# A change to a kernel

A Trainium2 kernel in Tile. Each change is traced through the code before it is run; then its result is given, and at the end why.

## The inputs

From the reference program:

~~~python
kernel_name = 'mk_conv_seq_d2_conv_nchw128_360a70'
~~~

The reference program's inputs, by name, type and shape:

~~~text
x: float32 [32, 128, 56, 56]
L0_conv_dw_kernel: float32 [128, 1, 7, 7]
L0_conv_dw_bias: float32 [128]
L0_conv_ln_gamma: float32 [128]
L0_conv_ln_beta: float32 [128]
L0_conv_Wg: float32 [128, 8]
L0_conv_bg: float32 [8]
L0_conv_W1: float32 [8, 128, 512]
L0_conv_b1: float32 [8, 512]
L0_conv_W2: float32 [8, 512, 128]
L0_conv_b2: float32 [8, 128]
L0_conv_layer_scale: float32 [128, 1, 1]
L1_conv_conv_w: float32 [64, 128, 3, 3]
L1_conv_bn1_g: float32 [64]
L1_conv_bn1_b: float32 [64]
L1_conv_bn1_m: float32 [64]
L1_conv_bn1_v: float32 [64]
L1_conv_cg1_w: float32 [4, 64, 1, 1]
L1_conv_cg1_b: float32 [4]
L1_conv_cgbn_g: float32 [4]
L1_conv_cgbn_b: float32 [4]
L1_conv_cgbn_m: float32 [4]
L1_conv_cgbn_v: float32 [4]
L1_conv_cg2_w: float32 [64, 4, 1, 1]
L1_conv_cg2_b: float32 [64]
L1_conv_tau: float32 [8, 1, 1]
~~~

## The kernel

This version passes the check below. Parts that the changes do not touch are left out, as marked.

~~~python
from contextlib import ExitStack
import concourse.bass as bass
import concourse.tile as tile
from concourse import mybir
from concourse._compat import with_exitstack
F32 = mybir.dt.float32
I32 = mybir.dt.int32
AF = mybir.ActivationFunctionType
ALU = mybir.AluOpType
AX = mybir.AxisListType
PSUM = bass.MemoryType.PSUM
DRAM = bass.MemoryType.DRAM
C = 128
H = W = 56
RP = 59
XL = 62 * RP + 6
NQ = H * RP
INT0 = 3 * RP + 3
NT = H // 2
E = 8
FF = 512
DD = 64
KF = 29
NPIX = H * W
P8 = 8
NB = H // P8
NP = NB * NB
NCB = NB + 1
PK = P8 * (P8 + 6)
CB = 8
PITCH = 144
BIG = 1.0e30
def interior(ap, h0, nh):
    at = INT0 + h0 * RP
    return ap[:, at : at + nh * RP].rearrange("p (h w) -> p h w", w=RP)[:, :, 0:W]
# ... lines 36 to 38 left out
def conv_seq_kernel(ctx: ExitStack, tc: tile.TileContext, t: dict, out: bass.AP, dbg: dict):
    nc = tc.nc
    NI = t["xp"].shape[0]
    HI = NI // 2
    J = HI * NP
    cap = int(1.25 * (NI * NPIX) / E)
    NSLOT = E * cap
    assert NI % 4 == 0 and cap % 4 == 0
    const = ctx.enter_context(tc.tile_pool(name="const", bufs=1))
    route = ctx.enter_context(tc.tile_pool(name="route", bufs=1))
    route2 = ctx.enter_context(tc.tile_pool(name="route2", bufs=1))
    dram = ctx.enter_context(tc.tile_pool(name="dram", bufs=1, space=DRAM))
    banks = tc.tile_pool(name="psum", bufs=8, space=PSUM)
    psum = banks.__enter__()
    def bank(name):
        return psum.tile([128, 512], F32, tag="bank", name=name)
    def load(pool, name, shape, src, eng=None):
        s = pool.tile(shape, F32, name=name, tag=name)
        (eng or nc.sync).dma_start(out=s, in_=src)
        return s
    ident = load(const, "ident", [128, 128], t["ident"])
    ones = const.tile([128, 128], F32, name="ones")
    nc.vector.memset(ones, 1.0)
    eps6 = const.tile([128, 1], F32, name="eps6")
    nc.vector.memset(eps6, 1.0e-6)
    xf = dram.tile([J * 128, PITCH], F32, name="xf")
    yf = dram.tile([NSLOT + 1, C], F32, name="yf")
    xfv = xf.rearrange("(j p) c -> p j c", p=128)
# ... lines 67 to 71 left out
    with tc.tile_pool(name="a1", bufs=1) as a1, tc.tile_pool(name="a2", bufs=2) as a2, tc.tile_pool(
        name="a3", bufs=3
    ) as a3, tc.tile_pool(name="a4", bufs=4) as a4:
# ... lines 75 to 105 left out
        def block(g, y, lg, t0, n):
# ... lines 107 to 109 left out
            made = {}
# ... lines 111 to 139 left out
            def across():
                made["yT"] = []
                for i0 in range(0, n, 4):
                    ni = min(4, n - i0)
                    pt = bank("pyt")
                    for i in range(ni):
                        nc.tensor.transpose(pt[:, i * 128 : (i + 1) * 128], y[:, t0 + i0 + i, :], ident)
                    yT = a4.tile([C, 512], F32, name="yT")
                    nc.scalar.copy(yT[:, : ni * 128], pt[:, : ni * 128])
                    made["yT"].append(yT)
            if n == 16:
                def logits():
                    pq = bank("plq")
                    for k in range(4):
                        nc.tensor.matmul(
                            pq[32 * k : 32 * (k + 1), :],
                            lhsT=wg,
                            rhs=made["yT"][k],
                            start=True,
                            stop=True,
                            tile_position=(0, 32 * k),
                        )
                    lq = made["lq"] = a2.tile([128, 512], F32, name="lq")
                    nc.scalar.copy(lq, pq)
                def back():
                    pl = bank("pl")
                    for i in range(4):
                        nc.tensor.transpose(
                            pl[:, i * 128 : (i + 1) * 128], made["lq"][:, i * 128 : (i + 1) * 128], ident
                        )
                    nc.vector.tensor_tensor(
                        out=lg[:, t0 : t0 + n, :].rearrange("p (k i) e -> p i k e", i=4),
                        in0=pl.rearrange("p (i k e) -> p i k e", i=4, k=4)[:, :, :, :E],
                        in1=bgB.unsqueeze(1).unsqueeze(1).broadcast_to([128, 4, 4, E]),
                        op=ALU.add,
                    )
            else:
                def logits():
                    pl = made["pl"] = bank("pl")
                    for i in range(n):
                        nc.tensor.matmul(
                            pl[:, i * E : (i + 1) * E],
                            lhsT=made["yT"][i // 4][:, i % 4 * 128 : (i % 4 + 1) * 128],
# ... lines 183 to 186 left out
                def back():
                    nc.vector.tensor_tensor(
                        out=lg[:, t0 : t0 + n, :],
                        in0=made["pl"][:, : n * E].rearrange("p (t e) -> p t e", e=E),
                        in1=bgB.unsqueeze(1).broadcast_to([128, n, E]),
                        op=ALU.add,
                    )
            return [stats, norm, across, logits, back]
        def choose(g, lg):
            cut = slice(g * TG, (g + 1) * TG)
# ... lines 197 to 199 left out
            for r in range(2):
# ... lines 201 to 203 left out
                nc.vector.tensor_reduce(out=top, in_=lg, axis=AX.X, op=ALU.max)
# ... lines 205 to 207 left out
                nc.vector.tensor_tensor(
                    out=cand, in0=cand, in1=revi.unsqueeze(1).broadcast_to(bE), op=ALU.mult
                )
                nc.vector.tensor_reduce(out=first, in_=cand, axis=AX.X, op=ALU.max)
# ... lines 212 to 214 left out
                if r == 0:
                    nc.vector.scalar_tensor_tensor(
# ... lines 217 to 220 left out
                        op0=ALU.mult,
                        op1=ALU.add,
                    )
                tops.append(top)
                hots.append(hot)
# ... lines 226 to 230 left out
            nc.scalar.activation(e1, e1, AF.Exp)
            nc.vector.tensor_scalar(out=e1, in0=e1, scalar1=1.0, scalar2=None, op0=ALU.min)
            nc.vector.tensor_scalar(out=m1, in0=e1, scalar1=1.0, scalar2=None, op0=ALU.add)
            nc.vector.reciprocal(m1, m1)
            nc.vector.tensor_scalar(out=m1, in0=m1, scalar1=0.5, scalar2=1.0, op0=ALU.max, op1=ALU.min)
            nc.vector.tensor_copy(w1, m1)
            nc.vector.tensor_tensor(out=w2, in0=e1, in1=m1, op=ALU.mult)
            nc.vector.tensor_copy(meta[:, :, 2], firsts[0][:, cut])
            nc.scalar.dma_start(out=xfv[:, cut, C:], in_=meta)
            hot = hots[0]
            nc.vector.tensor_tensor(out=hot, in0=hot, in1=hots[1], op=ALU.add)
            nc.vector.tensor_tensor(
# ... lines 243 to 245 left out
                op=ALU.mult,
# ... lines 247 to 249 left out
        def plan(g, y):
            lg = a2.tile([128, TG, E], F32, name="lg")
            at = {}
            t0 = 0
            for b, n in enumerate(sizes):
                for i, phase in enumerate(block(g, y, lg, t0, n)):
                    at.setdefault(b * 3 // 2 + i, []).append(phase)
                t0 += n
            last = max(at)
            at[last + 1] = [lambda: choose(g, lg)]
            return at
        behind = {}
        for g in range(HI // 2):
            y = a2.tile([128, TG, C], F32, name="y")
            for k in range(NS):
                conv(g, k * CB, y)
                for phase in behind.pop(k, []):
                    phase()
            for k in sorted(behind):
                for phase in behind[k]:
                    phase()
            behind = plan(g, y)
        for k in sorted(behind):
            for phase in behind[k]:
                phase()
    banks.__exit__(None, None, None)
    psum_c = tc.tile_pool(name="psum_c", bufs=6, space=PSUM)
    psum = psum_c.__enter__()
    psum_r = tc.tile_pool(name="psum_r", bufs=2, space=PSUM)
# ... lines 279 to 281 left out
    slot1 = route2.tile([128, J], I32, name="slot1")
    slot2 = route2.tile([128, J], I32, name="slot2")
# ... lines 284 to 287 left out
    with tc.tile_pool(name="b1", bufs=1) as b1, tc.tile_pool(name="b2", bufs=2) as b2, tc.tile_pool(
        name="c1", bufs=1
    ) as c1, tc.tile_pool(name="c2", bufs=2) as c2, tc.tile_pool(name="c4", bufs=4) as c4:
        below = load(b1, "below", [128, 128], t["below"])
        order = load(b1, "order", [128, 5, 128], t["order"])
        m_row, m_col, m_below, m_block, m_half = [order[:, i, :] for i in range(5)]
        reset = load(b1, "reset", [128, J], rowbc(t["reset"], 128))
        lane = load(b1, "lane", [128, 1], t["lane"])
        iota = load(b1, "iota", [128, WV], rowbc(t["iota"], 128))
        W1 = load(c1, "W1", [C, E, FF], t["W1"].rearrange("e c f -> c e f"))
# ... lines 298 to 300 left out
        b1t = load(c1, "b1t", [C, E, FF // C], t["b1"].rearrange("(e k) p -> p e k", e=E))
        b2t = load(c1, "b2t", [128, E * C], rowbc(t["b2"].rearrange("e c -> (e c)"), 128))
        lsB = load(c1, "lsB", [C, C], rowbc(t["layer_scale"], C))
        nc.vector.tensor_tensor(
# ... lines 305 to 307 left out
            op=ALU.mult,
        )
        b2v = b2t.rearrange("p (e c) -> p e c", e=E)
        nc.vector.tensor_tensor(out=b2v, in0=b2v, in1=lsB.unsqueeze(1).broadcast_to([128, E, C]), op=ALU.mult)
        zrow = c1.tile([1, C], F32, name="zrow")
        nc.vector.memset(zrow, 0.0)
        nc.sync.dma_start(out=yf[NSLOT : NSLOT + 1, :], in_=zrow)
        blocks = b1.tile([128, U, NC], F32, name="blocks")
        for u in range(U):
            nc.vector.tensor_scalar(
                out=blocks[:, u, :], in0=iota[:, :NC], scalar1=float(-u), scalar2=None, op0=ALU.add
            )
        token = b1.tile([128, WV], F32, name="token")
        nc.vector.tensor_scalar(
            out=token, in0=iota, scalar1=-128.0, scalar2=128.0, op0=ALU.add, op1=ALU.mult
        )
        nc.vector.tensor_scalar(out=token, in0=token, scalar1=lane, scalar2=None, op0=ALU.add)
        def count(op, thr, cnt, name):
            part = b2.tile([128, E], F32, name="part", tag="part")
            for e in range(E):
                junk = b2.tile([128, J], F32, name="junk", tag="junk")
                nc.vector.tensor_scalar(
# ... lines 330 to 335 left out
                    accum_out=part[:, e : e + 1],
# ... lines 337 to 342 left out
        for k in range(1, 25):
            step = 2.0 ** -k
            trial = b2.tile([128, E], F32, name="trial")
            cnt = b2.tile([128, E], F32, name="cnt")
            nc.vector.tensor_scalar(out=trial, in0=thr, scalar1=step, scalar2=None, op0=ALU.add)
            count(ALU.is_ge, trial, cnt, "pcnt")
            nc.vector.tensor_scalar(
                out=cnt, in0=cnt, scalar1=float(cap), scalar2=step, op0=ALU.is_ge, op1=ALU.mult
# ... lines 351 to 353 left out
        count(ALU.is_gt, thr, room, "pgt")
        nc.vector.tensor_scalar(out=room, in0=room, scalar1=-1.0, scalar2=float(cap), op0=ALU.mult, op1=ALU.add)
        HJ = J // 2
        NQB = J // NB
# ... lines 358 to 361 left out
        nc.vector.memset(s1f, float(NSLOT))
        nc.vector.memset(s2f, float(NSLOT))
        def listing(e, ids):
# ... lines 365 to 368 left out
            rows = b2.tile([128, NQB], F32, name="rows")
            base = b2.tile([128, NQB], F32, name="base")
            total = b2.tile([128, 1], F32, name="total")
            bank_ = {}
            steps = []
# ... lines 374 to 380 left out
            steps.append(masks)
            def along(h):
                cut = slice(h * HJ, (h + 1) * HJ)
                bank_["t"], bank_["u"] = rbank("prt"), rbank("pru")
                nc.tensor.matmul(bank_["t"][:, :HJ], lhsT=m_row, rhs=tie[:, cut], start=True, stop=True)
                nc.tensor.matmul(bank_["u"][:, :HJ], lhsT=m_col, rhs=tie[:, cut], start=True, stop=True)
            def along2(h):
                cut = slice(h * HJ, (h + 1) * HJ)
                nc.vector.tensor_tensor_scan(
# ... lines 390 to 393 left out
                    op0=ALU.mult,
# ... lines 395 to 399 left out
            for h in range(2):
                steps.append(lambda h=h: along(h))
                steps.append(lambda h=h: along2(h))
            def sums():
                nc.vector.tensor_copy(rows, incl.rearrange("p (q c) -> p q c", c=NB)[:, :, NB - 1])
                nc.vector.tensor_reduce(out=total, in_=rows, axis=AX.X, op=ALU.add)
            def rowsums():
                pb = bank_["b"] = rbank("prb")
                nc.tensor.matmul(pb[:, :NQB], lhsT=m_block, rhs=rows, start=True, stop=True)
                nc.tensor.matmul(pb[:, 128 : 128 + NQB], lhsT=m_below, rhs=rows, start=True, stop=True)
                nc.tensor.matmul(pb[:, 256:257], lhsT=m_half, rhs=total, start=True, stop=True)
            def ranks():
                pb = bank_["b"]
                nc.vector.tensor_copy(total, pb[:, 256:257])
                nc.vector.tensor_tensor_scan(
                    out=base, data0=onesj[:, :NQB], data1=pb[:, :NQB], initial=total, op0=ALU.mult, op1=ALU.add
                )
                nc.vector.tensor_tensor(out=base, in0=pb[:, 128 : 128 + NQB], in1=base, op=ALU.add)
                rv = rank.rearrange("p (q c) -> p q c", c=NB)
                nc.vector.tensor_tensor(
                    out=rv, in0=rv, in1=base.unsqueeze(2).broadcast_to([128, NQB, NB]), op=ALU.add
                )
            def kept():
                nc.vector.scalar_tensor_tensor(
                    out=tie, in0=rank, scalar=room[:, e : e + 1], in1=tie, op0=ALU.is_lt, op1=ALU.mult
                )
                nc.vector.tensor_tensor(out=keep, in0=keep, in1=tie, op=ALU.add)
            def before():
                nc.vector.tensor_tensor_scan(
                    out=incl, data0=onesj, data1=keep, initial=0.0, op0=ALU.mult, op1=ALU.add
# ... lines 430 to 435 left out
            def starts2():
                pb = bank_["s"]
                nc.vector.tensor_scalar(
                    out=start[:, 0:1], in0=pb[:, :1], scalar1=float(e * cap - NSLOT), scalar2=None, op0=ALU.add
# ... lines 440 to 443 left out
                nc.vector.tensor_scalar(
                    out=start[:, 2:3], in0=start[:, 1:2], scalar1=-1.0, scalar2=128.0, op0=ALU.mult, op1=ALU.add
                )
                nc.vector.tensor_tensor(out=start[:, 3:4], in0=pb[:, :1], in1=start[:, 1:2], op=ALU.subtract)
                nc.vector.tensor_scalar(
                    out=start[:, 3:4], in0=start[:, 3:4], scalar1=1.0 / 128, scalar2=None, op0=ALU.mult
# ... lines 450 to 453 left out
            def shifts():
# ... lines 455 to 457 left out
                nc.vector.scalar_tensor_tensor(
                    out=v[0][:, 128:], in0=rank, scalar=start[:, 2:3], in1=keep, op0=ALU.add, op1=ALU.mult
                )
            steps += [sums, rowsums, ranks, kept, before, starts, starts2, shifts]
            def move(k):
# ... lines 463 to 466 left out
                nc.vector.tensor_tensor(out=mv, in0=a, in1=bit, op=ALU.mult)
# ... lines 468 to 472 left out
            for k in range(nbit):
                steps.append(lambda k=k: move(k))
            val = b2.tile([128, U * 128], F32, name="val")
            hot = b2.tile([128, U, NC], F32, name="hot")
            def values():
                a = v[nbit % 2]
                vl = val[:, :WV]
                nc.vector.scalar_tensor_tensor(
                    out=vl, in0=a, scalar=128.0, in1=token, op0=ALU.mult, op1=ALU.add
                )
                nc.vector.scalar_tensor_tensor(out=vl, in0=a, scalar=0.0, in1=vl, op0=ALU.is_gt, op1=ALU.mult)
# ... lines 484 to 500 left out
            steps += [values, collect, done]
            def slots(r, s):
                if r == 0:
                    nc.vector.scalar_tensor_tensor(
                        out=incl, in0=incl, scalar=start[:, 0:1], in1=keep, op0=ALU.add, op1=ALU.mult
                    )
                nc.vector.scalar_tensor_tensor(
                    out=tie, in0=firsts[r], scalar=float(E - e), in1=incl, op0=ALU.is_equal, op1=ALU.mult
# ... lines 509 to 511 left out
            return steps, late
        def fetch(e, ids, c0):
# ... lines 514 to 517 left out
            pt = bank("pxt")
            for q in range(-(-ns // 128)):
                n = min(128, ns - q * 128)
                nc.gpsimd.indirect_dma_start(
                    out=xg[:n, q, :],
                    out_offset=None,
                    in_=xf,
                    in_offset=bass.IndirectOffsetOnAxis(ap=ids[:n, c0 + q : c0 + q + 1], axis=0),
                )
                nc.tensor.transpose(pt[:, q * 128 : q * 128 + n], xg[:n, q, :C], ident[:n, :n])
            gate = c4.tile([128, 4], F32, name="gate")
            gat2 = c4.tile([128, 4], F32, name="gat2")
            for n, q in spans(ns):
                for to, i, op in ((gate, 0, ALU.is_equal), (gat2, 1, ALU.not_equal)):
                    nc.vector.scalar_tensor_tensor(
                        out=to[:n, q],
                        in0=xg[:n, q, C + 2],
                        scalar=float(E - e),
                        in1=xg[:n, q, C + i],
                        op0=op,
                        op1=ALU.mult,
                    )
                nc.vector.tensor_tensor(out=gate[:n, q], in0=gate[:n, q], in1=gat2[:n, q], op=ALU.add)
            nc.vector.tensor_copy(xT[:, :ns], pt[:, :ns])
            return ns, xT, gate
        def spans(ns):
            full = ns // 128
            return ([(128, slice(0, full))] if full else []) + (
                [(ns % 128, slice(full, full + 1))] if ns % 128 else []
            )
        def expert(e, c0, ns, xT, gate):
            hT = c2.tile([C, FF // C, 512], F32, name="hT")
            for f in range(FF // C):
                ph = bank("ph")
# ... lines 552 to 554 left out
                nc.scalar.activation(hT[:, f, :ns], ph[:, :ns], AF.Gelu, bias=b1t[:, e, f : f + 1])
            py = bank("py")
# ... lines 557 to 568 left out
            for n, q in spans(ns):
# ... lines 570 to 573 left out
                    in1=b2v[:n, e : e + 1, :].broadcast_to([n, nq, C]),
                    op=ALU.add,
                )
                nc.vector.tensor_tensor(
                    out=yo[:n, q],
                    in0=yo[:n, q],
                    in1=gate[:n, q].unsqueeze(2).broadcast_to([n, nq, C]),
                    op=ALU.mult,
                )
                at = row0 + q.start * 128
                nc.sync.dma_start(
                    out=yf[at : at + nq * n, :].rearrange("(q p) c -> p q c", p=n), in_=yo[:n, q]
                )
        def idtile():
            return b2.tile([128, NC], I32, name="ids")
        ids = idtile()
        steps, late = listing(0, ids)
        for s in steps:
            s()
        chunks = list(range(0, NC, 4))
        now = fetch(0, ids, 0)
        for e in range(E):
            todo = late
            if e + 1 < E:
                ids2 = idtile()
                steps, late = listing(e + 1, ids2)
                todo = todo + steps
            per = -(-len(todo) // (len(chunks) - 1))
            for i, c0 in enumerate(chunks):
                if i + 1 < len(chunks):
                    then = fetch(e, ids, chunks[i + 1])
                elif e + 1 < E:
                    then = fetch(e + 1, ids2, 0)
                expert(e, c0, *now)
                now = then
                for s in todo[:per]:
                    s()
                todo = todo[per:]
            if e + 1 < E:
                ids = ids2
        nc.vector.tensor_copy(slot1, s1f)
        nc.vector.tensor_copy(slot2, s2f)
    psum_r.__exit__(None, None, None)
    psum_c.__exit__(None, None, None)
# ... lines 618 to 633 stand in the diff
        nc.vector.tensor_tensor(out=shift, in0=shift, in1=scale, op=ALU.mult)
# ... lines 635 to 645 stand in the diff
    rw = load(d1, "rw", [2 * W, 4 * KF], t["rw"])
# ... lines 647 to 795 stand in the diff
            ftf = feat[:, 8 * g * W : 8 * (g + 1) * W]
            nc.tensor.matmul(pre[:, : 8 * W], lhsT=attn, rhs=ftf, start=True, stop=True)
            nc.tensor.matmul(pim[:, : 8 * W], lhsT=meanw, rhs=ftf, start=True, stop=True)
            sr = d2.tile([128, 8 * W], F32, name="sr")
# ... lines 800 to 884 stand in the diff
    ang = 2 * np.pi * (np.outer(np.arange(H), k) % H) / H
    cos, sin = np.cos(ang), np.sin(ang)
    sin[:, 0] = 0
    sin[:, KF - 1] = 0
    R = np.concatenate([cos, sin], 1)
    alpha = np.tile(np.where((k == 0) | (k == KF - 1), 1.0, 2.0), 2)
    inv = (R * alpha / H).T
    eye = np.eye(2)
    rw = np.kron(eye, R)
    rh = np.einsum("hl,ab->habl", R, eye)
    ih = np.kron(eye, inv)
    iw = np.einsum("kw,ab->kabw", inv / 2, eye)
    blk = np.kron(np.eye(16), np.ones((8, 8)))
    p = np.arange(128)
    ph, pr, ps = p // 64, p // P8 % P8, p % P8
    half, row = ph[:, None] == ph[None, :], pr[:, None] == pr[None, :]
    one = half & (ps[:, None] == 0)
    m_row = (half & row).astype(f)
    m_block = one.astype(f)
    order = np.stack(
        [
            m_row,
            (half & row & (ps[:, None] < ps[None, :])).astype(f) - m_row,
            (one & (pr[:, None] < pr[None, :])).astype(f) - m_block,
            m_block,
            ((ph[:, None] < ph[None, :]) & (ps[:, None] == 0)).astype(f),
        ],
        1,
    )
    return {
        "ident": np.eye(128, dtype=f),
        "below": (p[:, None] < p[None, :]).astype(f),
        "order": order,
        "lane": p.astype(f)[:, None],
        "revi": (E - np.arange(E)).astype(f),
        "neg": ((blk - 1) * BIG).astype(f),
        "meanw": (blk / 8).astype(f),
        "eye2": np.tile(np.eye(DD), (2, 1)).astype(f),
        "rw": rw.astype(f),
        "rh": rh.reshape(2 * H, 4 * KF).astype(f),
        "ih": ih.astype(f),
        "iw": iw.reshape(4 * KF, 2 * W).astype(f),
    }
def layouts(np, v):
    f = np.float32
    x = np.asarray(v["x"])
    L0 = {k[8:]: np.asarray(a) for k, a in v.items() if k.startswith("L0_conv_")}
    L1 = {k[8:]: np.asarray(a) for k, a in v.items() if k.startswith("L1_conv_")}
    n = x.shape[0]
    xp = np.zeros((n, C, XL), f)
    xp[:, :, : 62 * RP].reshape(n, C, 62, RP)[:, :, 3 : 3 + H, 3 : 3 + W] = x
    big = np.zeros((n, C, NCB * P8, 3 + W + 3), f)
    big[:, :, 3 : 3 + H, 3 : 3 + W] = x
    x8 = np.zeros((n // 4, C // CB, P8, P8 + 6, CB, 2, 2, NCB, NB), f)
    for w in range(P8 + 6):
        cols = big[:, :, :, w : w + W : P8].reshape(2, n // 4, 2, C // CB, CB, NCB, P8, NB)
        x8[:, :, :, w] = cols.transpose(1, 3, 6, 4, 0, 2, 5, 7)
    taps = L0["dw_kernel"].reshape(C // CB, CB, 7, 7)
    wt = np.zeros((C // CB, P8, P8 + 6, CB, 2, P8, P8), f)
    for b in range(2):
        for r in range(P8):
            for ro in range(P8):
                dy = P8 * b + r - ro
                if 0 <= dy < 7:
# ... lines 949 to 962 stand in the diff
        "wt": wt.reshape(C // CB, PK, CB, 2, P8 * P8),
        "iota": np.arange(128 + n // 2 * NP, dtype=f),
        "reset": np.tile((np.arange(NB) > 0).astype(f), n // 2 * NB),
        "dw_bias": L0["dw_bias"],
        "ln_gamma": L0["ln_gamma"],
        "ln_beta": L0["ln_beta"],
        "Wg": np.concatenate([L0["Wg"], np.zeros((C, 32 - E), f)], 1),
        "bg": L0["bg"],
        "W1": L0["W1"],
        "b1": L0["b1"].reshape(E * FF // C, C),
        "W2": L0["W2"],
        "b2": L0["b2"],
# ... lines 975 to 982 stand in the diff
    }
def kernel(**inputs):
    import numpy as _np
    import concourse.bacc as _bacc
    import concourse.tile as _tile
    from concourse import mybir as _mybir
    from concourse.bass_utils import run_bass_kernel_spmd as _run
    nc = _bacc.Bacc("TRN2", target_bir_lowering=False, num_devices=1)
    arrays, t = {}, {}
    for name, a in {**layouts(_np, inputs), **constants(_np)}.items():
        a = _np.ascontiguousarray(a)
        arrays[f"in_{name}_dram"] = a
        t[name] = nc.dram_tensor(
            f"in_{name}_dram", a.shape, _mybir.dt.from_np(a.dtype), kind="ExternalInput"
        ).ap()
    shape = tuple(_np.asarray(inputs["x"]).shape)
    out = nc.dram_tensor("out_0_dram", shape, F32, kind="ExternalOutput").ap()
    with _tile.TileContext(nc) as tc:
        conv_seq_kernel(tc, t, out, {})
    r = _run(nc, [arrays], core_ids=[0])
    return r.results[0]["out_0_dram"]
~~~

## The check

Each version is built for the chip and then run in the instruction-level simulator with its race detector on. The run must end, and the outputs must be finite and agree with the reference within bounds. A version can fail by a data race, a semaphore race, a deadlock, NaN or inf, wrong values, a read of memory that it has not written, or a refusal by the build. The simulator fills memory that was never written with NaN and refuses most reads of bytes that still belong to an earlier tile. Tile gives a tile its slot at its first write; tiles of one tag take their slots in the order in which the code first writes them, while other ready work may be reordered; a deadlock over slots is found when the kernel is built. The race detector takes semaphore waits and drains, with what follows from them, as order. Queue order serves between TensorE's matmuls and transposes, except in the row-tile case below; on another engine it does not order a compute instruction's write after an earlier compute instruction's read, whatever the distance. It also counts as data races, when nothing orders them, two engines on one PSUM bank and 32-partition quadrant, reads included; two matmuls from different row tiles of one tiling mode into one bank and quadrant; and two Pool instructions in which different Q7 cores both read or both write the same 16 partitions, the cores being counted from each operand's start partition. A wait on an engine's compute instruction covers its earlier compute instructions. Most reads of SBUF or PSUM bytes last written under another tensor's name are refused, padding included.

## Change 1, to the kernel above

~~~diff
--- before.py
+++ after.py
@@ -618,16 +618,19 @@
     rkey.__exit__(None, None, None)
     d1 = ctx.enter_context(tc.tile_pool(name="d1", bufs=1))
     d2 = ctx.enter_context(tc.tile_pool(name="d2", bufs=2))
+    d3 = ctx.enter_context(tc.tile_pool(name="d3", bufs=3))
     d4 = ctx.enter_context(tc.tile_pool(name="d4", bufs=4))
-    psum = ctx.enter_context(tc.tile_pool(name="psum_d", bufs=7, space=PSUM))
+    ring = ctx.enter_context(tc.tile_pool(name="ring", bufs=5))
+    psum = ctx.enter_context(tc.tile_pool(name="psum_d", bufs=5, space=PSUM))
+    psumf = ctx.enter_context(tc.tile_pool(name="psum_f", bufs=2, space=PSUM))
     psum1 = ctx.enter_context(tc.tile_pool(name="psum_g", bufs=1, space=PSUM))
     eps5 = d1.tile([128, 1], F32, name="eps5")
     nc.vector.memset(eps5, 1.0e-5)
-    def batchnorm(name, n):
-        p = load(d1, name, [n, 5], t[name])
-        scale = d1.tile([n, 1], F32, name=name + "_scale")
-        shift = d1.tile([n, 1], F32, name=name + "_shift")
-        nc.scalar.activation(scale, p[:, 0:1], AF.Sqrt, bias=eps5[:n])
+    def batchnorm(name):
+        p = load(d1, name, [128, 5], t[name])
+        scale = d1.tile([128, 1], F32, name=name + "_scale")
+        shift = d1.tile([128, 1], F32, name=name + "_shift")
+        nc.scalar.activation(scale, p[:, 0:1], AF.Sqrt, bias=eps5)
         nc.vector.reciprocal(scale, scale)
         nc.vector.tensor_tensor(out=scale, in0=scale, in1=p[:, 1:2], op=ALU.mult)
         nc.vector.tensor_tensor(out=shift, in0=p[:, 4:5], in1=p[:, 3:4], op=ALU.subtract)
@@ -635,11 +638,11 @@
         nc.vector.tensor_tensor(out=shift, in0=shift, in1=p[:, 2:3], op=ALU.add)
         return scale, shift
     cw = load(d1, "cw", [C, 9, DD], t["conv_w"])
-    bsc, bsh = batchnorm("bn1", 128)
-    g1 = load(d1, "g1", [128, 8], t["cg1"])
-    g2 = load(d1, "g2", [8, 128], t["cg2"])
+    bsc, bsh = batchnorm("bn1")
+    g1 = load(d1, "g1", [128, 32], t["cg1"])
+    g2 = load(d1, "g2", [128, 128], t["cg2"])
     g2b = load(d1, "g2b", [128, 1], t["cg2_b"])
-    gsc, gbi = batchnorm("cgbn", 8)
+    gsc, gbi = batchnorm("cgbn")
     tau = load(d1, "tau", [128, 1], t["tau"])
     neg = load(d1, "neg", [128, 128], t["neg"])
     meanw = load(d1, "meanw", [128, 128], t["meanw"])
@@ -647,149 +650,164 @@
     rh = load(d1, "rh", [2 * H, 4 * KF], t["rh"])
     ih = load(d1, "ih", [4 * KF, 2 * H], t["ih"])
     iw = load(d1, "iw", [4 * KF, 2 * W], t["iw"])
-    def layer1_input(pr):
-        xps = []
+    NRB = NI // 2 * NB
+    rows = {}
+    def gather(r):
+        if r >= NRB:
+            return
+        xs = d3.tile([128, NB, C], F32, name="xs")
+        nc.sync.dma_start(out=xs, in_=xfv[:, r * NB : (r + 1) * NB, :C])
+        ys = []
+        for s in (slot1, slot2):
+            y = d4.tile([128, NB, C], F32, name="y")
+            for m in range(NB):
+                nc.gpsimd.indirect_dma_start(
+                    out=y[:, m, :],
+                    out_offset=None,
+                    in_=yf,
+                    in_offset=bass.IndirectOffsetOnAxis(ap=s[:, r * NB + m : r * NB + m + 1], axis=0),
+                )
+            ys.append(y)
+        rows[r] = xs, ys
+    def total(r):
+        if r >= NRB:
+            return
+        xs, ys = rows[r]
+        for y in ys:
+            nc.vector.tensor_tensor(out=xs, in0=xs, in1=y, op=ALU.add)
+    def place(r, xps):
+        xs, rb = rows.pop(r)[0], r % NB
+        for m0 in range(0, NB, 4):
+            nm = min(4, NB - m0)
+            pt = bank("pxs")
+            for m in range(nm):
+                nc.tensor.transpose(pt[:, m * 128 : (m + 1) * 128], xs[:, m0 + m, :], ident)
+            pv = pt[:, : nm * 128].rearrange("p (m i r s) -> p i r m s", m=nm, i=2, r=P8)
+            for i in range(2):
+                px = interior(xps[i], rb * P8, P8)[:, :, m0 * P8 : (m0 + nm) * P8]
+                px = px.rearrange("p r (m s) -> p r m s", m=nm)
+                nc.vector.tensor_tensor(out=px, in0=px, in1=pv[:, i], op=ALU.add)
+    def front(pr, xps, feat):
         for i in range(2):
-            xp = d4.tile([C, XL], F32, name="xp")
-            nc.sync.dma_start(out=xp, in_=t["xp"][pr + i * HI])
-            xps.append(xp)
-        def step(rb):
-            j0 = pr * NP + rb * NB
-            xs = d2.tile([128, NB, C], F32, name="xs")
-            nc.sync.dma_start(out=xs, in_=xfv[:, j0 : j0 + NB, :C])
-            for s in (slot1, slot2):
-                y = d4.tile([128, NB, C], F32, name="y")
-                for m in range(NB):
-                    nc.gpsimd.indirect_dma_start(
-                        out=y[:, m, :],
-                        out_offset=None,
-                        in_=yf,
-                        in_offset=bass.IndirectOffsetOnAxis(ap=s[:, j0 + m : j0 + m + 1], axis=0),
+            nc.sync.dma_start(out=xps[i], in_=t["xp"][pr + i * HI])
+        def feed(rb):
+            r = pr * NB + rb
+            place(r, xps)
+            total(r + 1)
+            gather(r + 3)
+        def taps(pf, g, k0):
+            for k in range(k0, k0 + 3):
+                o = ((k // 3) * 3 + 8 * g) * RP + (k % 3) * 3
+                for i in range(2):
+                    nc.tensor.matmul(
+                        pf[i * DD : (i + 1) * DD, : 8 * W],
+                        lhsT=cw[:, k, :],
+                        rhs=xps[i][:, o : o + 8 * RP].rearrange("p (h w) -> p h w", w=RP)[:, :, :W],
+                        start=(k == 0),
+                        stop=(k == 8),
                     )
-                nc.vector.tensor_tensor(out=xs, in0=xs, in1=y, op=ALU.add)
-            for m0 in range(0, NB, 4):
-                nm = min(4, NB - m0)
-                pt = bank("pxs")
-                for m in range(nm):
-                    nc.tensor.transpose(pt[:, m * 128 : (m + 1) * 128], xs[:, m0 + m, :], ident)
-                pv = pt[:, : nm * 128].rearrange("p (m i r s) -> p i r m s", m=nm, i=2, r=P8)
-                for i in range(2):
-                    px = interior(xps[i], rb * P8, P8)[:, :, m0 * P8 : (m0 + nm) * P8]
-                    px = px.rearrange("p r (m s) -> p r m s", m=nm)
-                    nc.vector.tensor_tensor(out=px, in0=px, in1=pv[:, i], op=ALU.add)
-        return xps, [lambda rb=rb: step(rb) for rb in range(NB)]
-    following = layer1_input(0)
-    def ahead():
-        if following[1]:
-            following[1].pop(0)()
-    while following[1]:
-        ahead()
-    def across(src, n, to, copy):
-        for i0 in range(0, n, 4):
+            if k0 == 6:
+                nc.scalar.activation(
+                    feat[:, 8 * g * W : 8 * (g + 1) * W], pf[:, : 8 * W], AF.Gelu, scale=bsc, bias=bsh
+                )
+        feed(0)
+        yield NB * 64
+        for g in range(NB):
+            if g + 1 < NB:
+                feed(g + 1)
+                yield NB * 64
+            pf = psumf.tile([128, 512], F32, name="pf")
+            for k0 in (0, 3, 6):
+                taps(pf, g, k0)
+                yield 3 * 8 * W
+    dve, act = nc.vector.tensor_copy, nc.scalar.copy
+    K2 = 2 * KF
+    def transform(src, n, m, by, to, copy, more=None):
+        M = by.shape[1]
+        def turn(i0):
             ni = min(4, n - i0)
             pt = bank("pt")
             for i in range(ni):
-                s = src(i0 + i)
-                m = to.shape[0]
-                nc.tensor.transpose(pt[:m, i * 128 : (i + 1) * 128], s, ident)
-            copy(
-                to[:, i0 : i0 + ni, :].rearrange("p i c -> p (i c)"),
-                pt[: to.shape[0], : ni * 128],
-            )
-            yield i0
-    def along(frm, i0, n, by, to, copy):
-        ni = min(4, n - i0)
-        M = by.shape[1]
-        pm = bank("pm")
-        for i in range(ni):
-            nc.tensor.matmul(
-                pm[:, i * M : (i + 1) * M], lhsT=frm[:, i0 + i, :], rhs=by, start=True, stop=True
-            )
-        copy(to(i0, ni), pm[:, : ni * M])
-    def transform(src, n, mid, by, to, copy1, copy2):
+                nc.tensor.transpose(pt[:m, i * 128 : (i + 1) * 128], src(i0 + i), ident)
+            mid = ring.tile([128, 4, 128], F32, name="mid")
+            dve(mid[:m, :ni, :].rearrange("p i c -> p (i c)"), pt[:m, : ni * 128])
+            return i0, ni, mid
+        def product(i0, ni, mid):
+            pm = bank("pm")
+            for i in range(ni):
+                nc.tensor.matmul(
+                    pm[:, i * M : (i + 1) * M], lhsT=mid[:m, i, :], rhs=by, start=True, stop=True
+                )
+            copy(to(i0, ni), pm[:, : ni * M])
+            if more:
+                more(i0, ni, mid)
         last = None
-        for i0 in across(src, n, mid, copy1):
-            if last is not None:
-                along(mid, last, n, by, to, copy2)
-            last = i0
-        along(mid, last, n, by, to, copy2)
-    dve, act = nc.vector.tensor_copy, nc.scalar.copy
-    K2 = 2 * KF
-    for pr in range(NI // 2):
-        xps = following[0]
-        following = layer1_input(pr + 1) if pr + 1 < NI // 2 else ([], [])
-        feat = d1.tile([128, NPIX], F32, name="feat")
-        F0 = d2.tile([2 * W, NT, 128], F32, name="F0", tag="mid")
+        for i0 in range(0, n, 4):
+            this = turn(i0)
+            yield this[1] * 64
+            if last:
+                product(*last)
+                yield last[1] * M
+            last = this
+        product(*last)
+        yield last[1] * M
+    def back(pr, xps, feat):
         T1 = d1.tile([128, H * K2], F32, name="T1", tag="chan")
         pg = psum1.tile([128, 128], F32, name="pg")
-        rows = across(lambda j: feat[:, j * 2 * W : (j + 1) * 2 * W], NT, F0, dve)
-        def behind(j0):
-            along(F0, j0, NT, rw, lambda j, n: T1[:, 2 * j * K2 : 2 * (j + n) * K2], act)
-            for j in range(j0, j0 + 4):
+        def gram(j0, nj, F0):
+            for j in range(nj):
                 nc.tensor.matmul(
-                    pg, lhsT=F0[:, j, :], rhs=F0[:, j, :], start=(j == 0), stop=(j == NT - 1)
-                )
-        for g in range(NT // 4 + 2):
-            if g < NT // 4:
-                h0 = 8 * g
-                pf = bank("pf")
-                for k in range(9):
-                    o = ((k // 3) * 3 + h0) * RP + (k % 3) * 3
-                    for i in range(2):
-                        nc.tensor.matmul(
-                            pf[i * DD : (i + 1) * DD, : 8 * W],
-                            lhsT=cw[:, k, :],
-                            rhs=xps[i][:, o : o + 8 * RP].rearrange("p (h w) -> p h w", w=RP)[:, :, :W],
-                            start=(k == 0),
-                            stop=(k == 8),
-                        )
-                nc.scalar.activation(
-                    feat[:, h0 * W : (h0 + 8) * W], pf[:, : 8 * W], AF.Gelu, scale=bsc, bias=bsh
-                )
-            if 0 < g <= NT // 4:
-                next(rows)
-            if g > 1:
-                behind(4 * (g - 2))
-            if g in (3, 6):
-                ahead()
-        T2 = d2.tile([2 * H, KF, 128], F32, name="T2", tag="mid")
+                    pg, lhsT=F0[: 2 * W, j, :], rhs=F0[: 2 * W, j, :],
+                    start=(j0 + j == 0), stop=(j0 + j == NT - 1),
+                )
+        yield from transform(
+            lambda j: feat[:, j * 2 * W : (j + 1) * 2 * W], NT, 2 * W, rw,
+            lambda j, n: T1[:, 2 * j * K2 : 2 * (j + n) * K2], act, gram,
+        )
+        yield -1
+        nrm = d2.tile([128, 1], F32, name="nrm")
+        gb = d2.tile([128, 128], F32, name="gb")
+        at_ = d2.tile([128, 128], F32, name="at_")
+        attn = d2.tile([128, 128], F32, name="attn")
+        mx = d2.tile([128, 1], F32, name="mx")
+        zs = d2.tile([128, 1], F32, name="zs")
+        def weights1():
+            nc.vector.scalar_tensor_tensor(
+                out=gb, in0=pg, scalar=1.0, in1=ident, op0=ALU.mult, op1=ALU.mult, accum_out=nrm
+            )
+            nc.scalar.activation(nrm, nrm, AF.Sqrt, scale=float(NPIX), bias=eps6)
+            nc.vector.reciprocal(nrm, nrm)
+            nc.vector.tensor_scalar(
+                out=gb, in0=pg, scalar1=nrm, scalar2=float(NPIX), op0=ALU.mult, op1=ALU.mult
+            )
+        def weights2():
+            pgt = bank("pgt")
+            nc.tensor.transpose(pgt[:, :128], gb, ident)
+            nc.vector.tensor_scalar(
+                out=at_, in0=pgt[:, :128], scalar1=nrm, scalar2=tau, op0=ALU.mult, op1=ALU.mult
+            )
+            nc.vector.tensor_tensor(out=at_, in0=at_, in1=neg, op=ALU.add)
+            nc.vector.tensor_reduce(out=mx, in_=at_, axis=AX.X, op=ALU.max, negate=True)
+            nc.scalar.activation(at_, at_, AF.Exp, bias=mx, accum_out=zs)
+            nc.vector.reciprocal(zs, zs)
+            nc.vector.tensor_scalar(out=at_, in0=at_, scalar1=zs, scalar2=None, op0=ALU.mult)
+        def weights3():
+            pat = bank("pat")
+            nc.tensor.transpose(pat[:, :128], at_, ident)
+            nc.vector.tensor_copy(attn, pat[:, :128])
         Q = d1.tile([128, K2, K2], F32, name="Q")
         Qv = Q.rearrange("p (a k) l -> p k a l", a=2)
-        transform(
-            lambda k: T1[:, bass.DynSlice(k, 2 * H, step=KF)],
-            KF,
-            T2,
-            rh,
-            lambda k, n: Qv[:, k : k + n],
-            dve,
-            lambda o, i: act(o, i.rearrange("p (k a l) -> p k a l", a=2, l=K2)),
-        )
-        ahead()
-        nrm = d2.tile([128, 1], F32, name="nrm")
-        gb = d2.tile([128, 128], F32, name="gb")
-        nc.vector.scalar_tensor_tensor(
-            out=gb, in0=pg, scalar=1.0, in1=ident, op0=ALU.mult, op1=ALU.mult, accum_out=nrm
-        )
-        nc.scalar.activation(nrm, nrm, AF.Sqrt, scale=float(NPIX), bias=eps6)
-        nc.vector.reciprocal(nrm, nrm)
-        nc.vector.tensor_scalar(
-            out=gb, in0=pg, scalar1=nrm, scalar2=float(NPIX), op0=ALU.mult, op1=ALU.mult
-        )
-        pgt = bank("pgt")
-        nc.tensor.transpose(pgt[:, :128], gb, ident)
-        at_ = d2.tile([128, 128], F32, name="at_")
-        nc.vector.tensor_scalar(out=at_, in0=pgt[:, :128], scalar1=nrm, scalar2=tau, op0=ALU.mult, op1=ALU.mult)
-        nc.vector.tensor_tensor(out=at_, in0=at_, in1=neg, op=ALU.add)
-        mx = d2.tile([128, 1], F32, name="mx")
-        nc.vector.tensor_reduce(out=mx, in_=at_, axis=AX.X, op=ALU.max, negate=True)
-        zs = d2.tile([128, 1], F32, name="zs")
-        nc.scalar.activation(at_, at_, AF.Exp, bias=mx, accum_out=zs)
-        nc.vector.reciprocal(zs, zs)
-        nc.vector.tensor_scalar(out=at_, in0=at_, scalar1=zs, scalar2=None, op0=ALU.mult)
-        pat = bank("pat")
-        nc.tensor.transpose(pat[:, :128], at_, ident)
-        attn = d2.tile([128, 128], F32, name="attn")
-        nc.vector.tensor_copy(attn, pat[:, :128])
+        parts = {1: weights1, 7: weights2, 13: weights3}
+        for i, w in enumerate(
+            transform(
+                lambda k: T1[:, bass.DynSlice(k, 2 * H, step=KF)], KF, 2 * H, rh,
+                lambda k, n: Qv[:, k : k + n],
+                lambda o, p: act(o, p.rearrange("p (k a l) -> p k a l", a=2, l=K2)),
+            )
+        ):
+            if i in parts:
+                parts[i]()
+            yield w
         def attend(g):
             pre = bank("pre")
             pim = bank("pim")
@@ -800,85 +818,125 @@
             si = d2.tile([128, 8 * W], F32, name="si")
             nc.scalar.activation(sr, pre[:, : 8 * W], AF.Square)
             nc.scalar.activation(si, pim[:, : 8 * W], AF.Square)
-            nc.vector.tensor_tensor(out=sr, in0=sr, in1=si, op=ALU.add)
+            nc.vector.tensor_tensor(out=ftf, in0=sr, in1=si, op=ALU.add)
+            return 2 * 8 * W
+        def attended(g):
             for i in range(2):
-                oa = d2.tile([DD, 8, W], F32, name="oa")
+                oa = ring.tile([128, 8 * W], F32, name="oa", tag="o")
+                ov = oa[:DD].rearrange("p (h w) -> p h w", w=W)
                 nc.scalar.activation(
-                    oa.rearrange("p h w -> p (h w)"), sr[i * DD : (i + 1) * DD, :], AF.Sqrt
-                )
-                nc.vector.tensor_tensor(out=oa, in0=oa, in1=interior(xps[i], 8 * g, 8)[:DD], op=ALU.add)
-                nc.sync.dma_start(out=out[pr + i * HI, :DD, 8 * g : 8 * g + 8, :], in_=oa)
+                    oa[:DD], feat[i * DD : (i + 1) * DD, 8 * g * W : 8 * (g + 1) * W], AF.Sqrt
+                )
+                nc.vector.tensor_tensor(out=ov, in0=ov, in1=interior(xps[i], 8 * g, 8)[:DD], op=ALU.add)
+                nc.sync.dma_start(out=out[pr + i * HI, :DD, 8 * g : 8 * g + 8, :], in_=ov)
         cc, cs = Q[:, :KF, :KF], Q[:, :KF, KF:]
         scq, ssq = Q[:, KF:, :KF], Q[:, KF:, KF:]
         X = d1.tile([128, 2, KF, KF], F32, name="X")
         Y = d1.tile([128, 2, KF, KF], F32, name="Y")
         nc.vector.tensor_tensor(out=X[:, 0], in0=cc, in1=ssq, op=ALU.subtract)
         nc.vector.tensor_tensor(out=X[:, 1], in0=cc, in1=ssq, op=ALU.add)
+        yield attend(0)
         nc.vector.tensor_tensor(out=Y[:, 0], in0=scq, in1=cs, op=ALU.add)
         nc.vector.tensor_tensor(out=Y[:, 1], in0=scq, in1=cs, op=ALU.subtract)
+        yield attend(1)
+        yield attend(2)
         Xf = X.rearrange("p s k l -> p (s k l)")
         Yf = Y.rearrange("p s k l -> p (s k l)")
         NF = 2 * KF * KF
-        rest = list(range(NT // 4))
-        for f0 in range(0, NF, 421):
-            f1 = min(NF, f0 + 421)
-            attend(rest.pop(0))
-            pq = bank("pq")
-            nc.tensor.matmul(pq[:8, : f1 - f0], lhsT=g1, rhs=Xf[:, f0:f1], start=True, stop=True)
-            c1_ = d2.tile([8, 421], F32, name="c1_")
-            nc.scalar.activation(c1_[:, : f1 - f0], pq[:8, : f1 - f0], AF.Gelu, scale=gsc, bias=gbi)
-            pq2 = bank("pq2")
-            nc.tensor.matmul(pq2[:, : f1 - f0], lhsT=g2, rhs=c1_[:, : f1 - f0], start=True, stop=True)
+        cuts = [slice(f0, min(NF, f0 + 421)) for f0 in range(0, NF, 421)]
+        pq = bank("pq")
+        for k, f in enumerate(cuts):
+            nf = f.stop - f.start
+            nc.tensor.matmul(
+                pq[32 * k : 32 * (k + 1), :nf], lhsT=g1, rhs=Xf[:, f], start=True, stop=True,
+                tile_position=(0, 32 * k),
+            )
+        c1_ = d1.tile([128, 421], F32, name="c1_")
+        nc.scalar.activation(c1_, pq[:, :421], AF.Gelu, scale=gsc, bias=gbi)
+        yield 421
+        yield attend(3)
+        pq2 = [bank("pq2") for f in cuts]
+        for k, f in enumerate(cuts):
+            nf = f.stop - f.start
+            q = slice(32 * k, 32 * (k + 1))
+            nc.tensor.matmul(
+                pq2[k][:, :nf], lhsT=g2[q, :], rhs=c1_[q, :nf], start=True, stop=True,
+                tile_position=(32 * k, 0),
+            )
+        for k, f in enumerate(cuts):
+            nf = f.stop - f.start
             gt = d2.tile([128, 421], F32, name="gt")
-            nc.scalar.activation(gt[:, : f1 - f0], pq2[:, : f1 - f0], AF.Sigmoid, bias=g2b)
-            nc.vector.tensor_tensor(out=Xf[:, f0:f1], in0=Xf[:, f0:f1], in1=gt[:, : f1 - f0], op=ALU.mult)
-            nc.vector.tensor_tensor(out=Yf[:, f0:f1], in0=Yf[:, f0:f1], in1=gt[:, : f1 - f0], op=ALU.mult)
-            if len(rest) == 5:
-                ahead()
+            nc.scalar.activation(gt[:, :nf], pq2[k][:, :nf], AF.Sigmoid, bias=g2b)
+            nc.vector.tensor_tensor(out=Xf[:, f], in0=Xf[:, f], in1=gt[:, :nf], op=ALU.mult)
+            nc.vector.tensor_tensor(out=Yf[:, f], in0=Yf[:, f], in1=gt[:, :nf], op=ALU.mult)
+        yield 421
         nc.vector.tensor_tensor(out=cc, in0=X[:, 1], in1=X[:, 0], op=ALU.add)
         nc.vector.tensor_tensor(out=ssq, in0=X[:, 1], in1=X[:, 0], op=ALU.subtract)
         nc.vector.tensor_tensor(out=scq, in0=Y[:, 0], in1=Y[:, 1], op=ALU.add)
         nc.vector.tensor_tensor(out=cs, in0=Y[:, 0], in1=Y[:, 1], op=ALU.subtract)
-        while rest:
-            attend(rest.pop(0))
-        ahead()
-        T3 = d2.tile([4 * KF, KF, 128], F32, name="T3", tag="mid")
+        for g in range(4, NB):
+            yield attend(g)
+        yield -2
         T4 = d1.tile([128, K2 * H], F32, name="T4", tag="chan")
-        transform(
-            lambda k: Q[:, 2 * k : 2 * k + 2, :].rearrange("p a l -> p (a l)"), KF, T3, ih,
-            lambda k, n: T4[:, 2 * k * H : 2 * (k + n) * H], dve, act,
+        for i, w in enumerate(
+            transform(
+                lambda k: Q[:, 2 * k : 2 * k + 2, :].rearrange("p a l -> p (a l)"), KF, 4 * KF, ih,
+                lambda k, n: T4[:, 2 * k * H : 2 * (k + n) * H], act,
+            )
+        ):
+            if i % 2 and i // 2 < NB:
+                attended(i // 2)
+            yield w
+        yield -1
+        def absolute(at, pm):
+            j0, nj = at
+            for i in range(2):
+                ob = ring.tile([128, 8 * W], F32, name="ob", tag="o")
+                ov = ob[DD:].rearrange("p (b j w) -> p b j w", b=2, w=W)
+                nc.scalar.activation(
+                    ov, pm[i * DD : (i + 1) * DD].rearrange("p (j b w) -> p b j w", b=2, w=W), AF.Abs
+                )
+                px = xps[i][DD:, INT0 : INT0 + H * RP].rearrange("p (b j w) -> p b j w", b=2, w=RP)
+                nc.vector.tensor_tensor(out=ov, in0=ov, in1=px[:, :, j0 : j0 + nj, :W], op=ALU.add)
+                po = out[pr + i * HI, DD:].rearrange("c (b j) w -> c b j w", b=2)
+                nc.sync.dma_start(out=po[:, :, j0 : j0 + nj, :], in_=ov)
+        yield from transform(
+            lambda j: T4[:, bass.DynSlice(j, 4 * KF, step=NT)], NT, 4 * KF, iw,
+            lambda j, n: (j, n), absolute,
         )
-        ahead()
-        T5 = d2.tile([4 * KF, NT, 128], F32, name="T5", tag="mid")
-        def absolute(j0, pm):
-            for i in range(2):
-                ob = d2.tile([128, 2, 4, W], F32, name="ob")
-                nc.scalar.activation(
-                    ob[DD:],
-                    pm[i * DD : (i + 1) * DD].rearrange("p (j b w) -> p b j w", b=2, w=W),
-                    AF.Abs,
-                )
-                px = xps[i][DD:, INT0 : INT0 + H * RP].rearrange("p (b j w) -> p b j w", b=2, w=RP)
-                nc.vector.tensor_tensor(out=ob[DD:], in0=ob[DD:], in1=px[:, :, j0 : j0 + 4, :W], op=ALU.add)
-                po = out[pr + i * HI, DD:].rearrange("c (b j) w -> c b j w", b=2)
-                nc.sync.dma_start(out=po[:, :, j0 : j0 + 4, :], in_=ob[DD:])
-        def finish(j0):
-            pm = bank("pm")
-            for j in range(4):
-                nc.tensor.matmul(
-                    pm[:, j * 2 * W : (j + 1) * 2 * W], lhsT=T5[:, j0 + j, :], rhs=iw, start=True, stop=True
-                )
-            absolute(j0, pm[:, : 8 * W])
-        last = None
-        for j0 in across(lambda j: T4[:, bass.DynSlice(j, 4 * KF, step=NT)], NT, T5, dve):
-            if last is not None:
-                finish(last)
-                if j0 == 16:
-                    ahead()
-            last = j0
-        finish(last)
-        while following[1]:
-            ahead()
+    MAIN = 2 * (NT * (64 + 4 * KF) + KF * (64 + 4 * KF)) + NT * 128 + NB * 16 * W + 2 * 421
+    FRONT = NB * (NB * 64 + 9 * 8 * W)
+    LEAD = MAIN // 6
+    for r in range(3):
+        gather(r)
+    total(0)
+    def pair():
+        return (
+            [d4.tile([C, XL], F32, name="xp") for i in range(2)],
+            d2.tile([128, NPIX], F32, name="feat"),
+        )
+    this = pair()
+    for w in front(0, *this):
+        pass
+    for pr in range(NI // 2):
+        then, steps = None, iter(())
+        if pr + 1 < NI // 2:
+            then = pair()
+            steps = front(pr + 1, *then)
+        made = fed = 0
+        for w in back(pr, *this):
+            made += max(w, 0)
+            goal = max(0, made - LEAD) * FRONT // (MAIN - LEAD)
+            if w < 0:
+                goal = max(goal, fed - w * 3 * 8 * W)
+            while fed < goal:
+                f = next(steps, None)
+                if f is None:
+                    break
+                fed += f
+        for w in steps:
+            pass
+        this = then
 def constants(np):
     f = np.float32
     k = np.arange(KF)
@@ -949,14 +1007,14 @@
                     for so in range(P8):
                         for dx in range(7):
                             wt[:, r, so + dx, :, b, ro, so] = taps[:, :, dy, dx]
-    cg1 = np.zeros((2, DD, 2, 4), f)
-    cg2 = np.zeros((2, 4, 2, DD), f)
+    cg1 = np.zeros((2, DD, 32), f)
+    cg2 = np.zeros((4, 32, 2, DD), f)
     for i in range(2):
-        cg1[i, :, i, :] = L1["cg1_w"].reshape(4, DD).T
-        cg2[i, :, i, :] = L1["cg2_w"].reshape(DD, 4).T
+        cg1[i, :, 4 * i : 4 * i + 4] = L1["cg1_w"].reshape(4, DD).T
+        cg2[:, 4 * i : 4 * i + 4, i, :] = L1["cg2_w"].reshape(DD, 4).T
     zero = np.zeros(DD, f)
     def bn(v, g, b, m, bias):
-        return np.tile(np.stack([v, g, b, m, bias], 1), (2, 1))
+        return np.tile(np.stack([v, g, b, m, bias], 1), (128 // len(v), 1))
     return {
         "xp": xp,
         "x8": x8.reshape(n // 4, C // CB, PK, CB, 4 * NCB * NB),
@@ -975,8 +1033,8 @@
         "layer_scale": L0["layer_scale"].reshape(C),
         "conv_w": L1["conv_w"].transpose(1, 2, 3, 0).reshape(C, 9, DD),
         "bn1": bn(L1["bn1_v"], L1["bn1_g"], L1["bn1_b"], L1["bn1_m"], zero),
-        "cg1": cg1.reshape(128, 8),
-        "cg2": cg2.reshape(8, 128),
+        "cg1": cg1.reshape(128, 32),
+        "cg2": cg2.reshape(128, 128),
         "cgbn": bn(L1["cgbn_v"], L1["cgbn_g"], L1["cgbn_b"], L1["cgbn_m"], L1["cg1_b"]),
         "cg2_b": np.tile(L1["cg2_b"], 2)[:, None],
         "tau": np.tile(np.repeat(L1["tau"].reshape(8), 8), 2)[:, None],
~~~

### Trace

1. Diff in order.
 - Pools: `d3` and `ring` added. PSUM goes from 7+1 banks to `psum_d` 5 + `psum_f` 2 + `psum_g` 1.
 - `batchnorm` loads 128 rows. `g1` becomes [128, 32] and `g2` [128, 128].
 - `layer1_input` is split into `gather`, `total` and `place`, with tags `xs` (3) and `y` (4).
 - `front` is a generator: it loads `xps`, runs the conv into `pf`, and writes `feat`.
 - `transform` uses ring tag `mid` (5) in place of the old `mid` tiles `F0`, `T2`, `T3` and `T5`.
 - `back` is a generator. `attend` writes its sum into `feat`; `attended` takes the root and stores it. Tag `o` has 5 slots.
 - Channel gate: one `pq` holds four column tiles, `c1_` is [128, 421], and four `pq2` banks serve row tiles.
 - The driver loop interleaves front and back. The host layouts for `cg1`, `cg2` and `bn` change.

2. Banks: 5 + 2 + 1 = 8, which matches the eight 2 KiB banks per partition. `bank` uses the rebound `psum`, as earlier rebindings in the same function do. This closes.

3. Space: added are one `feat` (12544 bytes per partition), `mid` 5 x 2048, `o` 5 x 1792 and one more `xs` (3584), about 35 KB. Removed are the two `mid` slots of 29 x 512 (29696 together), two `oa` and two `ob` (about 7 KB), and one `c1_` slot. The net is near zero or slightly negative, so the sum is skipped.

4. Can the slots of `y` deadlock? `gather(0)`, `gather(1)` and `gather(2)` come before `total(0)`, and they need six `y` tiles in four slots. The fifth `y` needs the first released, whose last reader is `total(0)` on VectorE. That reader needs only row 0's gathers and is not queued behind the fifth `y`, so it can run. On a middle trip, `feed` at r=10 places row 10, totals row 11 and gathers row 13. Row 13's `y` slots were row 11's, released by `total(11)`; its `xs` slot was row 10's, released by `place(10)`. On the last trips the guard `r >= NRB` returns. No cycle is found.

5. Are `xp` and `feat` overwritten early? Each pair takes two `xp` of four and one `feat` of two. Pair 2's first writes are traced during `back(1)`, after every use in `back(0)`. The release therefore comes from instructions already traced. This closes.

6. Conv: `taps(pf, g, k0)` runs k0 = 0, 3, 6, so start falls at k=0 and stop at k=8. The two halves lie on partitions 0-63 and 64-127, hence different quadrants, and a PSUM zero region is bank by quadrant by the Trainium skill's PSUM page. Other matmuls traced between yields use other banks. Group g=6 reaches input rows up to 48+6+7 = 61, inside 62; rows past the last placed block are padding from the host. `feed(g + 1)` precedes group g, so the rows it needs are placed. This closes.

7. `transform` for n=28: seven turns, with each product one turn behind, so two `mid` tiles are live against five slots. `gram` reads `mid` rows `: 2 * W`, written as `mid[:m]` with m=112. For n=29 the last chunk has ni=1. The yields number 1 + 2*7 + 1 = 16, so indices 1, 7 and 13 in `parts` all occur and `attn` is written before `attend(0)`. `gb` is written before `weights2`. This closes.

8. `attend` overwrites `ftf` after both matmuls read it; `gram` and T1 read `feat` earlier in the trace, and Tile orders the write after them. In `attended`, the yields of the third transform number 16, odd indices 1..13 give blocks 0..6, so all seven are stored. The VectorE add takes `ov` and `interior(...)[:DD]`, both from partition 0. In `absolute` both start at partition 64. This closes.

9. Gate stage, host side: `cg1` puts channel weights in columns 4i..4i+3 of 32 and zeros elsewhere. `cg2` repeats the matching rows in four blocks of 32, zeros elsewhere. `bn` for four values tiles 32 times, giving 128 rows. Rows 8..31 of a block come out as finite `Gelu(bias)` values times zero weights. The values agree.

10. Gate stage, PSUM: `NF = 2 * KF * KF` = 2 x 841 = 1682. The cuts are 0:421, 421:842, 842:1263 and 1263:1682. The last has nf = 419, since 4 x 421 = 1684. The writes are `pq[32 * k : 32 * (k + 1), :nf]`: for k = 0, 1, 2 columns 0..420, and for k = 3 partitions 96-127, columns 0..418 only.

11. Who writes columns 419 and 420 of partitions 96-127? The next instruction is `nc.scalar.activation(c1_, pq[:, :421], AF.Gelu, scale=gsc, bias=gbi)`, over all 128 partitions and 421 columns. No memset of `pq` is printed between `pq = bank("pq")` and that read, and the fragment from the diff is contiguous there. `start=True` clears only written bits over the zero region, not data, as the Trainium skill's PSUM page says, so it does not fill those two columns. The old code read `pq[:8, : f1 - f0]`, exactly what its matmul wrote.

12. Could those bytes count as owned? `pq` is a fresh tile in tag `bank`, whose five slots have been used many times by then by `pt`, `pm`, `pre` and `pim`. Several of those wrote past column 420: `pre` writes columns 0..447 over 128 partitions. So the two columns on partitions 96-127 hold an earlier tile's bytes, or never-written ones. Later use of only `c1_[q, :nf]` does not matter, since the read itself touches them. The rule for the check refuses such a read, and it happens on every schedule in the first `back`.

13. Row tiles: `g2[q, :]` and `c1_[q, :nf]` start at 32k, and each k writes its own `pq2[k]` bank, so row tiles do not share a bank. `pq2` reads stop at nf. Four banks plus a fifth for the front are available, and `pq` is released after its activation. No fault here.

14. Weighing: slots, ordering, values and space close on the printed lines. The remaining fault is the 421-column read of `pq` whose last quadrant has 419 written columns; it is met for certain in the first pair. The forecast is a refused read of bytes the tile did not write.

Verdict before the run: it reads memory that it has not written, or goes out of bounds (chance of passing: 4 in 100).

### Result

The version read memory that it had not written, or went out of bounds.

~~~text
RuntimeError: Attempt to read data for psum tensor pq_27541 (id: 2198) accessed memory that's potentially conflicting with
  - pim_27500 (line 54, id: 2193)
~~~

## Trying a fix

Steps 10 to 12 found this. `pq_27541` (id 2198) is the tile read; `pim_27500` (id 2193, line 54) is the earlier `bank` tile whose bytes remain in columns 419 and 420 of partitions 96-127. On partitions 96-127 the activation can stop at the last cut's `nf`.

~~~diff
--- before.py
+++ after.py
@@ -853,5 +853,6 @@
             )
         c1_ = d1.tile([128, 421], F32, name="c1_")
-        nc.scalar.activation(c1_, pq[:, :421], AF.Gelu, scale=gsc, bias=gbi)
+        nc.scalar.activation(c1_[:96], pq[:96, :421], AF.Gelu, scale=gsc[:96], bias=gbi[:96])
+        nc.scalar.activation(c1_[96:, :nf], pq[96:, :nf], AF.Gelu, scale=gsc[96:], bias=gbi[96:])
         yield 421
         yield attend(3)
~~~

After the loop `nf` is 419, so the two activations read exactly what the four matmuls wrote, and the last gate matmul reads only `c1_[96:128, :419]`. No tile or slot is added, and both starts, 0 and 96, begin a quadrant. The build got through its slot check, so the remaining risk lies in faults met after this read: the row-tiled gate matmuls, the in-place `feat` sums or the interleaved front. None is found on the printed lines. Chance of passing: 87 in 100.

The patched version passed the check.

The run confirms that ending the read on partitions 96-127 at column 419 removes the refused access, and nothing later in the program fails the check; the patched version was not run on a chip. This is a cure: no stale word is read, and no order is added. It gives up the single activation for two, while packing and row tiles stay. A memset of `pq[96:, 419:421]` before the matmuls was another place to mend, not run.

## Why change 1 failed

The rule that decides the case comes from the check: most reads of bytes that still belong to an earlier tile are refused, and this activation's read is one of them. The Trainium skill's PSUM page closes the one escape, since `first_mm` clears bits over the zero region, not data. Before the change one width, `f1 - f0`, bounded both the matmul and the read of each slice.

By the code a chip would give the same output: the stale words reach only `c1_[96:128, 419:421]`, and the matmul reads `c1_[q, :nf]` with `nf` = 419 (not run). Only the checker objects.

The trace in hindsight. The forecast was right, by the true cause; steps 10 to 12 decided it. Step 12 left open whether the bytes were an earlier tile's or never written; the message settles the former and names `pim`, one of the tiles listed there. Recounts hold: 16 yields for n=29, 8 banks, `pre` and `pim` 448 columns wide. Step 8 misnames the readers of `feat`: `gram` reads `mid`, as step 7 says, T1 is filled from products of `mid`, and the transposes in `turn` are what read `feat`; its conclusion about order stands. The patched version leaves the pools, the slot rotation, the generators and the row-tiled `pq2` banks alone, so the closures in steps 2 to 9 and 13 fit the pass. No second fault was named, and none showed.

To carry over. When a change packs several uneven slices into quadrants of one PSUM tile and reads them with one instruction, compare the width written in each slice with the width read from it. Where a slice is narrower, end its read there or write the rest first.
